# A change to a kernel

A Trainium2 kernel in raw Bass. Each change is traced through the code before it is run; then its result is given, and at the end why.

## The inputs

The reference program's inputs, by name, type and shape:

~~~text
x: float32 [8, 256, 128]
cond_64: float32 [8, 64]
mask_BxS_bf1: bool [8, 256]
L0_cond_g_norm: float32 [128]
L0_cond_Wq: float32 [128, 1024]
L0_cond_Wkv: float32 [128, 128]
L0_cond_q_scale: float32 [64]
L0_cond_k_scale: float32 [64]
L0_cond_null_attn_bias: float32 [16]
L0_cond_w0: float32 [1, 128]
L0_cond_b0: float32 [128]
L0_cond_g0: float32 [128]
L0_cond_w1: float32 [128, 128]
L0_cond_b1: float32 [128]
L0_cond_g1: float32 [128]
L0_cond_w2: float32 [128, 16]
L0_cond_b2: float32 [16]
L0_cond_Wout: float32 [1024, 128]
L0_cond_g_out: float32 [128]
L0_ffn_clip_x: float32 [1]
L0_ffn_clip_down: float32 [1]
L0_ffn_w_gate: float32 [352, 128]
L0_ffn_w_up: float32 [352, 128]
L0_ffn_w_down: float32 [128, 352]
~~~

## The kernel

This version passes the check below. Parts that the changes do not touch are left out, as marked.

~~~python
from contextlib import ExitStack
import concourse.bass as bass
from concourse import mybir
F32 = mybir.dt.float32
F32R = mybir.dt.float32r
BF16 = mybir.dt.bfloat16
I8 = mybir.dt.int8
I32 = mybir.dt.int32
U8 = mybir.dt.uint8
U16 = mybir.dt.uint16
ALU = mybir.AluOpType
ACT = mybir.ActivationFunctionType
AX = mybir.AxisListType
P = 128
B, N, C = 8, 256, 128
H, D = 16, 64
HP = H // 2
I = 352
# ... lines 19 to 25 left out
KEYS1 = N + 2
KEYS0 = P + 1
KEYS = KEYS1 + KEYS0 + 1
BW = N + 2
TABW = N + P - 1
L_EXP, L_RECIP, L_NORM, L_TRANS, L_EVAC, L_VAL, L_OUT = 1, 2, 2, 5, 6, 8, 9
Q_FIRST = 4
Q_SQUARE, Q_POWER, Q_NORMALISE, Q_TRANS, Q_SPLIT = 1, 2, 3, 4, 5
FLUSH = 16
class Step:
    def __init__(self, b, parity, h, kind="loop"):
        self.b, self.parity, self.h, self.kind = b, parity, h, kind
        self.live = kind != "flush"
        self.next = (b + 1, 1 - parity) if kind in ("loop", "first") else None
        self.prev = (b - 1, 1 - parity) if kind != "first" else None
    def head(self, lag):
        h = self.h - lag
        if h >= 0:
            return (self.b * H + h, self.parity, h) if self.live else None
        return ((self.b - 1) * H + h + H, 1 - self.parity, h + H) if self.kind != "first" else None
    def quarter(self, lag):
        h = self.h - lag - Q_FIRST
        if h % 4 or not (self.next if h >= 0 else self.kind in ("loop", "last")):
            return None
        n, parity = self.next if h >= 0 else (self.b, self.parity)
        q = h % H // 4
        return 4 * n + q, q, parity
    def pair(self, lag):
        h = self.h - lag
        return self.b * HP + h // 2 if h >= 0 else (self.b - 1) * HP + (h + H) // 2
# ... lines 56 to 58 left out
def over_batches(eng, step):
    for h in range(H):
        step(Step(0, 0, h, "first"))
    with eng.Fori(0, (B - 2) // 2) as i:
        for h in range(H):
            step(Step(2 * i + 1, 1, h))
        for h in range(H):
            step(Step(2 * i + 2, 0, h))
    for h in range(H):
        step(Step(B - 1, 1, h, "last"))
    for h in range(FLUSH):
        step(Step(B, 0, h, "flush"))
def build(nc, x, cond, mask, g_norm, Wq, Wkv, q_scale, k_scale, null_bias, w0, b0, g0, w1, b1, g1, w2, b2,
          Wout, g_out, clip_x, clip_down, w_gate, w_up, w_down, out):
    table_dram = nc.dram_tensor("relative_table", [H, TABW], F32, kind="Internal")
    with ExitStack() as ctx:
# ... lines 75 to 78 left out
        prob = sb("prob", [P, 2, H, KEYS])
        early = prob[:, 1, :, :].rearrange("p h k -> p (h k)")
        wq = early[:, 0:H * D]
        hid, hidn = (early[:, at:at + 2 * C].rearrange("p (t c) -> p t c", t=2) for at in (H * D, H * D + 2 * C))
        late = prob[:, 0, :, :].rearrange("p h k -> p (h k)")
        wrow = late[:, 0:3 * IT * P].rearrange("p (k t c) -> p k t c", k=3, t=IT)
        ident = sb("ident", [P, P])
        identb = sb("identb", [P, P], BF16)
        neghalf = sb("neghalf", [P, 16])
        X = sb("X", [P, 2 * B, C])
        gcol = sb("gcol", [P, 1])
        wqh = sb("wqh", [P, H * D], F32R)
        wql = sb("wql", [P, H * D], F32R)
        wkv = sb("wkv", [P, 2 * D])
        wout = sb("wout", [P, HP, C])
        gout = sb("gout", [P, 1])
# ... lines 95 to 99 left out
        vnull = sb("vnull", [P, HP, H])
        unull = sb("unull", [H, C])
        nb = sb("nb", [P, H])
        mask_u = sb("mask_u", [1, B * N], U8)
        mask_min = sb("mask_min", [1, 1], I32)
        mrow = sb("mrow", [P, B, KEYS], BF16)
        ones_row = sb("ones_row", [P, P], BF16)
        bias = sb("bias", [P, H, BW])
        w0b, b0b, g0b, b1b, g1b = (sb(n, [P, C]) for n in ("w0b", "b0b", "g0b", "b1b", "g1b"))
        w1s = sb("w1s", [P, C])
        w2s = sb("w2s", [P, H])
        b2c = sb("b2c", [H, 1])
        pos_i = sb("pos_i", [P, 2], I32)
        pos = sb("pos", [P, 2])
        hidT = sb("hidT", [P, N])
        table = sb("table", [H, TABW])
# ... lines 116 to 130 left out
        xn = sb("xn", [P, 2, C])
        xTh = [sb(f"xTh{i}", [P, N], F32R) for i in range(2)]
        xTl = [sb(f"xTl{i}", [P, N], F32R) for i in range(2)]
        xTr = sb("xTr", [P, N])
        kv = sb("kv", [P, 2, 2 * D])
# ... lines 136 to 139 left out
        kz = sb("kz", [P, 2, P])
        kT = [sb(f"kT{i}", [P, KEYS1]) for i in range(2)]
# ... lines 142 to 145 left out
        qT = [sb(f"qT{i}", [P, HP, N]) for i in range(2)]
        score = sb("score", [P, 4, KEYS])
        negmax = sb("negmax", [P, 2, H, 2])
        rowsum = sb("rowsum", [P, 2, H, 2])
        rrow = sb("rrow", [P, 2, H, 2])
        pT = sb("pT", [P, 4, 3 * P])
        oT = sb("oT", [P, 2, HP, N])
        pnT = sb("pnT", [H, N])
        ost = sb("ost", [P, 2, 6])
        omv = sb("omv", [P, 2, 2])
        ors = sb("ors", [P, 2])
        yn = sb("yn", [P, 2, C])
        yT = sb("yT", [P, B * N])
        ymax = sb("ymax", [P, B])
# ... lines 160 to 163 left out
        spare_o = oT[:, :, :, :].rearrange("p a k n -> p (a k n)")
        words = B * N // 4
# ... lines 166 to 173 left out
        spare = prob[:, :, :, :].rearrange("p a h k -> p (a h k)")
        hT = spare[:, 0:IT * B * N].rearrange("p (f n) -> p f n", f=IT)
        res = spare[:, IT * B * N:(IT + 1) * B * N].rearrange("p (t c) -> p t c", c=C)
        hmax = sb("hmax", [P, 4 * IT])
        last_gate, last_up = (spare[:, IT * B * N + 1024 * a:IT * B * N + 1024 * (a + 1)]
                              .rearrange("p (a n) -> p a n", a=2) for a in range(2))
        sds = sb("sds", [P, C])
# ... lines 181 to 190 stand in the diff
        ld_x0, ld_x, ld_proj, ld_mlp0, ld_mlp, ld_rows, ld_misc, ld_wout, ld_ffn = (sem(n) for n in (
            "ld_x0", "ld_x", "ld_proj", "ld_mlp0", "ld_mlp", "ld_rows", "ld_misc", "ld_wout", "ld_ffn"))
        table_out, stored = sem("table_out"), sem("stored")
        ld_bias = [sem(f"ld_bias{k}") for k in range(4)]
        consts = sem("consts")
# ... lines 196 to 204 left out
        xT_done, xT_ready, xT_low, kv_done, kv_ready = (sem(n) for n in (
            "xT_done", "xT_ready", "xT_low", "kv_done", "kv_ready"))
        w_pad, unull_done, unull_ready, vnull_ready, sig_exp = (sem(n) for n in (
            "w_pad", "unull_done", "unull_ready", "vnull_ready", "sig_exp"))
        wq_high, wq_low, ld_w1 = sem("wq_high"), sem("wq_low"), sem("ld_w1")
        k_n2, k_clamp, k_rk, kz_ready, kT_done, kT_ready = (sem(n) for n in (
            "k_n2", "k_clamp", "k_rk", "kz_ready", "kT_done", "kT_ready"))
        q_done, q_sq, q_n2, q_clamp, q_rq, q_norm, qT_done, qT_ready = (sem(n) for n in (
            "q_done", "q_sq", "q_n2", "q_clamp", "q_rq", "q_norm", "qT_done", "qT_ready"))
        s_done, scored, exped, inverted, normed = (sem(n) for n in (
            "s_done", "scored", "exped", "inverted", "normed"))
        pT_done, pT_ready, o_done, oT_ready = (sem(n) for n in ("pT_done", "pT_ready", "o_done", "oT_ready"))
        n_done, n_ready, y_done, y_stat, y_aggr, y_eps, y_rstd, y_norm, yT_done, yT_ready, y_max = (sem(n) for n in (
            "n_done", "n_ready", "y_done", "y_stat", "y_aggr", "y_eps", "y_rstd", "y_norm", "yT_done", "yT_ready",
# ... lines 219 to 234 left out
        def _(sp):
# ... lines 236 to 240 left out
            for dst, src in ((gcol[:, :], col(g_norm)), (wkv[:, :], Wkv), (wq[:, :], Wq),
# ... lines 242 to 247 left out
            for k in range(4):
                for blk in range(2):
                    toeplitz = bass.AP(table_dram, 4 * k * TABW + blk * P, [[1, P], [TABW, 4], [1, P]])
                    sp.dma_start(bias[:, 4 * k:4 * k + 4, blk * (P + 1) + 1:(blk + 1) * (P + 1)], toeplitz)\
                      .then_inc(ld_bias[k], 16)
            for dst, src in ((vcol[0:D, :], col(cond[1])), (vcol[D:P, :], col(cond[1])), (gout[:, :], col(g_out)),
# ... lines 254 to 270 left out
        def _(pool):
            pool.memset(ident[:, :], 0.0).then_inc(consts, 1)
# ... lines 273 to 275 left out
            pool.affine_select(out=ident[:, :], in_=ident[:, :], compare_op=ALU.not_equal, fill=1.0, base=0,
# ... lines 277 to 282 left out
            def power(src, dst, n, width, before, clamped, done, eps):
                before()
                if eps:
                    pool.tensor_scalar(src, src, EPS, 1.0, ALU.add, ALU.mult).then_inc(clamped, 1)
# ... lines 287 to 299 left out
            def y_power(m):
                power(omv[:, :, 1], ors[:, :], m, 2, lambda: held(pool, y_aggr, 2 * (m + 1), pool_passed),
# ... lines 302 to 310 left out
            mlp_power(1)
            pool.dma_start(wout[:, :, :], Wout.rearrange("(k p) c -> p k c", p=P)).then_inc(ld_wout, 16)
            k_power(0)
            pool.wait_ge(ld_rows, 16 * 2)
            pool.tensor_copy(bias[:, :, 0:1], nb[:, :].unsqueeze(2)).then_inc(null_column, 1)
# ... lines 316 to 322 stand in the diff
                    q_power(c, q)
                if head := s.head(L_NORM):
                    g, par, h = head
                    held(pool, inverted, g + 1, pool_passed)
                    for t, cols in ((1, slice(0, KEYS1)), (0, slice(KEYS1, KEYS1 + KEYS0))):
                        pool.tensor_scalar(prob[:, par, h, cols], prob[:, par, h, cols], rrow[:, par, h, t:t + 1],
                                           1.0, ALU.mult, ALU.mult).then_inc(normed, 1)
                if s.kind == "last" and s.h == 10:
                    pool.wait_ge(n_done, s.b)
                    pool.memset(wrow[:, 0:2, IT - 1, :], 0.0).then_inc(w_pad, 1)
                    pool.memset(wrow[:, 2, IT - 1, IL:P], 0.0).then_inc(w_pad, 1)
                if s.next and s.h == 0:
                    x_power(s.next[0])
                if s.prev and s.h == 12:
                    y_power(s.prev[0])
            over_batches(pool, step)
            def over_partitions(k):
                pool.wait_ge(f_v, 1 + 4 * k)
                pool.partition_all_reduce(gmax[:, k:k + 1], amax[:, k:k + 1], P,
                                          bass.bass_isa.ReduceOp.absmax).then_inc(f_p, 1)
            over_partitions(0)
            for k in range(4):
                pool.wait_ge(last_ready, 2 * (k + 1))
                pool.tensor_tensor(hT[:, IT - 1, 512 * k:512 * k + 512], last_gate[:, k % 2, :], last_up[:, k % 2, :],
                                   ALU.mult).then_inc(last_done, 1)
            over_partitions(1)
            for k in range(3):
                pool.wait_ge(scaled, k + 1)
                pool.tensor_tensor(res[:, 4 * k:4 * k + 4, :], res[:, 4 * k:4 * k + 4, :], X[:, 4 * k:4 * k + 4, :],
                                   ALU.add).then_inc(res_ready, 1)
        @block.scalar
        def _(act):
# ... lines 355 to 376 stand in the diff
                act.activation(sq[:, :, :], ps[:, :].rearrange("p (h d) -> p h d", d=D), ACT.Square).then_inc(q_sq, 1)
            def mlp_silu(layer, meanwhile):
                act.wait_ge(mlp_v, 5 + 4 * layer)
                act.activation(hid[:, :, :], hidn[:, :, :], ACT.Silu).then_inc(mlp_a, 1)
                meanwhile()
                act.wait_ge(mlp_t, 2 * layer + 1)
                act.copy(hidT[:, :], bank[0][:, 0:N]).then_inc(mlp_a, 1)
            act.wait_ge(consts, 2)
            act.activation(table_load[:, 0:1], neghalf[:, 0:1], ACT.Silu)
# ... lines 386 to 400 stand in the diff
            def ffn_weights(h):
                if h in (11, 12, 13):
                    k = h - 11
                    act.wait_ge(w_t, k + 1)
                    act.copy(wT[:, k, :, :], score_ps[k % 2][:, 0:IT * P].rearrange("p (t c) -> p t c", t=IT))\
                       .then_inc(w_a, 1)
                if h == 14:
                    act.wait_ge(w_t, 4)
                    act.copy(sdrow[:, :], score_ps[1][:, 0:C]).then_inc(w_a, 1)
            def step(s):
                if head := s.head(L_EVAC):
                    g, par, h = head
                    act.wait_ge(pT_done, g + 1)
                    pair = s.pair(L_EVAC)
                    if not isinstance(pair, int) or pair > 1:
                        act.wait_ge(o_done, pair - 1)
                    act.copy(pT[:, h % 4, :], trans_ps[h % 2][:, 0:3 * P]).then_inc(pT_ready, 1)
# ... lines 418 to 434 stand in the diff
                        act.wait_ge(ld_misc, 16 * 5)
# ... lines 436 to 445 stand in the diff
                        act.wait_ge(scored, 2 * g + (1 if t else 2))
                        act.activation(prob[:, par, h, cols], score[:, h % 4, cols], ACT.Exp, scale=-1.0,
                                       bias=negmax[:, par, h, t:t + 1],
                                       accum_out=rowsum[:, par, h, t:t + 1]).then_inc(exped, 1)
            over_batches(act, step)
            act.activation(table_load[:, 2:3], neghalf[:, 0:1], ACT.Silu)
            for k in range(4):
                for f in range(IT):
# ... lines 454 to 462 left out
                    else:
                        if k > 1:
                            act.wait_ge(last_done, k - 1)
                        if k < 2:
                            cols = slice(512 * (k + 2), 512 * (k + 2) + 512)
                            act.wait_ge(x8, k + 3)
                            act.copy(xqb[:, cols], xq[:, cols]).then_inc(xq_ready, 1)
                        act.activation(last_gate[:, k % 2, :], gate_ps[f][:, :], ACT.Silu,
                                       scale=sgu[:, 0, f:f + 1]).then_inc(last_ready, 1)
                        act.activation(last_up[:, k % 2, :], up_ps[f][:, :], ACT.Copy,
                                       scale=sgu[:, 1, f:f + 1]).then_inc(last_ready, 1)
            for k in range(4):
                for f in range(IT):
                    act.wait_ge(h8, k * IT + f + 1)
# ... lines 477 to 497 stand in the diff
                    pe.wait_ge(q_norm, c)
                for xx, ww in ((xTh, wqh), (xTh, wql), (xTl, wqh)):
                    last = pe.matmul(ps[:, :], xx[par][:, P * (q % 2):P * (q % 2) + P],
                                     ww[:, 512 * (q // 2):512 * (q // 2) + 512], start=xx is xTh and ww is wqh,
                                     stop=xx is xTl)
                last.then_inc(q_done, 1)
            def qT_make(c):
                pe.wait_ge(q_norm, c + 1)
                if not isinstance(c, int) or c > 0:
                    pe.wait_ge(qT_ready, c)
                for k in range(4):
                    head_pair = qn[:, 2 * k:2 * k + 2, :].rearrange("p a d -> p (a d)")
                    last = pe.transpose(qT_ps[:, k * P:k * P + P], head_pair, ident[:, :])
                last.then_inc(qT_done, 1)
            def mlp_turn(layer):
                pe.wait_ge(mlp_a, 2 * layer + 1)
                for t in range(2):
                    last = pe.transpose(bank[0][:, t * P:t * P + P], hid[:, t, :], ident[:, :])
                last.then_inc(mlp_t, 1)
                pe.wait_ge(mlp_a, 2 * layer + 2)
            pe.wait_ge(consts, 3)
            pe.wait_ge(ld_w1, 16)
            mlp_turn(0)
# ... lines 521 to 529 stand in the diff
            pe.wait_ge(kv_ready, 1)
            pe.wait_ge(null_v, 2)
            pe.transpose(misc[:, 0:P], kz[:, 0, :], ident[:, :]).then_inc(null_t, 1)
            mlp_turn(1)
            pe.wait_ge(ld_mlp, 16 * 4)
# ... lines 535 to 541 stand in the diff
            pe.wait_ge(mask_ready, 1)
            least = pe.value_load(mask_min[:, :])
            qT_make(1)
            pe.wait_ge(mlp_v, 11)
            def ffn_weights(h):
                if h in (10, 11, 12):
                    k = h - 10
                    pe.wait_ge(w_v, 3 + k)
                    pe.wait_ge(scored, 2 * B * H)
                    if k > 1:
                        pe.wait_ge(w_a, k - 1)
                    for t in range(IT):
                        last = pe.matmul(score_ps[k % 2][:, t * P:t * P + P], wintb[:, k, t, :], identb[:, :],
                                         start=True, stop=True)
                    last.then_inc(w_t, 1)
                if h == 13:
                    pe.wait_ge(w_a, 2)
# ... lines 559 to 570 stand in the diff
                    k = s.h // 2
                    if s.h == 0:
                        pe.wait_ge(kT_ready, s.b + 1)
                        pe.wait_ge(qT_ready, 4 * s.b + 2)
                    if s.h == HP:
                        pe.wait_ge(qT_ready, 4 * s.b + 4)
                    if not isinstance(g, int) or g > 1:
                        pe.wait_ge(scored, 2 * g)
                    if masked:
                        for a in range(2):
                            pe.matmul(score_ps[a][:, 0:KEYS1 + KEYS0], ones_row[:, :], mrow[:, s.b, 0:KEYS1 + KEYS0],
                                      start=True, stop=True)
                    for t, at, c0 in ((1, 0, 0), (0, KEYS1, P + 1)):
                        for a in range(2):
                            rows = slice(a * D, a * D + D)
                            product = pe.matmul(score_ps[a][:, at:at + KEYS1 - c0],
                                                qT[s.parity][rows, k, t * P:t * P + P], kT[s.parity][rows, c0:KEYS1],
# ... lines 588 to 603 stand in the diff
                    if not isinstance(g, int) or g > 1:
                        pe.wait_ge(pT_ready, g - 1)
# ... lines 606 to 611 stand in the diff
                    if h == 1:
                        pe.wait_ge(v_ready, (s.b if s.h >= L_VAL else s.b - 1) + 1)
                    pair = s.pair(L_VAL)
                    if not isinstance(pair, int) or pair > 0:
                        pe.wait_ge(oT_ready, pair)
                    for blk, c0, c1, i0 in ((1, 0, N, 0), (0, N, N + P, P)):
                        for a in range(2):
                            last = pe.matmul(val_ps[a * D:a * D + D, i0:N], val[par][:, blk, :],
# ... lines 620 to 681 stand in the diff
            with pe.Else():
                over_batches(pe, lambda s: step(s, False))
            pe.wait_ge(w_a, 4)
            for k in range(4):
                pe.wait_ge(xq_ready, k + 1)
                for f in range(IT):
# ... lines 688 to 690 left out
                    elif k:
# ... lines 692 to 714 left out
        def _(dve):
            def x_stats(n):
                for t in range(2):
                    dve.bn_stats(stat[:, t, :], X[:, 2 * n + t, :]).then_inc(x_stat, 1)
# ... lines 719 to 721 left out
            def x_normalise(n):
                dve.wait_ge(x_rstd, n + 1)
                dve.wait_ge(x_aggr, 2 * (n + 1))
                for t in range(2):
                    dve.tensor_scalar(xn[:, t, :], X[:, 2 * n + t, :], mv[:, t, 0:1], rstd[:, t:t + 1],
                                      ALU.subtract, ALU.mult).then_inc(x_norm, 1)
            def xT_split_low(n, par):
                dve.wait_ge(xT_ready, 2 * (n + 1))
                dve.tensor_tensor(xTl[par][:, :], xTr[:, ::-1], xTh[par][:, :].bitcast(F32),
                                  ALU.subtract).then_inc(xT_low, 1)
            def k_norm2(n):
                dve.wait_ge(kv_ready, n + 1)
                for t in range(2):
                    dve.tensor_tensor_reduce(ksq[:, t, :], kv[:, t, 0:D], kv[:, t, 0:D], 1.0, 0.0,
                                             ALU.mult, ALU.add, kn2[:, t:t + 1]).then_inc(k_n2, 1)
            def k_scale_out(src, t):
                dst = kz[:, t, :].rearrange("p (a r) -> p a r", r=D)
                return dve.scalar_tensor_tensor(dst, src.unsqueeze(1).broadcast_to([P, 2, D]), rk[:, t:t + 1],
                                                qks[:, :].unsqueeze(1).broadcast_to([P, 2, D]), ALU.mult, ALU.mult)
            def k_normalise(n):
                dve.wait_ge(k_rk, n + 1)
                for t in range(2):
                    last = k_scale_out(kv[:, t, 0:D], t)
# ... lines 745 to 748 left out
            def q_normalise(c, q, ps):
                dve.wait_ge(q_rq, c + 1)
                if not isinstance(c, int) or c > 0:
                    dve.wait_ge(qT_done, c)
                dve.tensor_tensor(qn[:, :, :], ps[:, :].rearrange("p (h d) -> p h d", d=D),
                                  rq[:, q, :].unsqueeze(2).broadcast_to([P, 8, D]), ALU.mult).then_inc(q_norm, 1)
            def qT_evac(c, q, par):
                dve.wait_ge(qT_done, c + 1)
                dve.tensor_copy(qT[par][:, 4 * (q // 2):4 * (q // 2) + 4, P * (q % 2):P * (q % 2) + P],
                                qT_ps[:, :].rearrange("p (k i) -> p k i", k=4)).then_inc(qT_ready, 1)
            def mlp_norm(k, g, meanwhile):
                layer = k // 4
                dve.wait_ge(mlp_v, k)
                for t in range(2):
                    last = dve.bn_stats(mst[:, t, :], hid[:, t, :])
# ... lines 764 to 770 left out
                for t in range(2):
                    last = dve.tensor_scalar(hidn[:, t, :], hid[:, t, :], mmv[:, t, 0:1], mrs[:, t:t + 1],
                                             ALU.subtract, ALU.mult)
                last.then_inc(mlp_v, 1)
                dve.wait_ge(mlp_v, k + 2)
                dve.tensor_tensor(hidn[:, :, :], hidn[:, :, :], g[:, :].unsqueeze(1).broadcast_to([P, 2, C]),
                                  ALU.mult).then_inc(mlp_v, 1)
# ... lines 778 to 781 left out
            for t in range(2):
                last = dve.scalar_tensor_tensor(hid[:, t, :], w0b[:, :], pos[:, t:t + 1], b0b[:, :], ALU.mult, ALU.add)
# ... lines 784 to 791 left out
            dve.tensor_scalar(wkv[:, :], wkv[:, :], gcol[:, 0:1], None, ALU.mult).then_inc(proj_ready, 1)
            dve.tensor_tensor_reduce(ksq[:, 0, :], condk[:, :], condk[:, :], 1.0, 0.0, ALU.mult, ALU.add,
                                     kn2[:, 0:1]).then_inc(null_v, 1)
            dve.tensor_scalar(wq[:, :], wq[:, :], gcol[:, 0:1], None, ALU.mult).then_inc(proj_ready, 1)
# ... lines 796 to 798 left out
            dve.tensor_tensor(hid[:, :, :], bank[1][:, 0:N].rearrange("p (t c) -> p t c", t=2),
# ... lines 800 to 805 left out
            dve.scalar_tensor_tensor(qks[:, :], qs[:, :], SCALE, ks[:, :], ALU.mult, ALU.mult).then_inc(proj_ready, 1)
            dve.wait_ge(consts, 8)
            dve.tensor_copy(identb[:, :], ident[:, :]).then_inc(mlp_v, 1)
# ... lines 809 to 813 left out
            mask_v = mask_u[:, :].rearrange("p (b n) -> p b n", b=B)
            dve.tensor_scalar(mrow[0:1, :, KEYS1 + 1:KEYS1 + P + 1], mask_v[:, :, ::-1][:, :, P:N], 1.0, -NEG,
                              ALU.subtract, ALU.mult).then_inc(mask_ready, 1)
            dve.wait_ge(mlp_t, 4)
            dve.tensor_scalar(table[:, P - 1:TABW], bank[1][0:H, 0:N], b2c[:, 0:1], None, ALU.add).then_inc(mlp_v, 1)
# ... lines 819 to 823 left out
            dve.sem_inc(yT_ready, 1)
# ... lines 825 to 829 left out
            keys1 = mrow[0:1, :, 0:KEYS1].rearrange("p b (t k) -> p b t k", t=2)[:, :, :, 1:P + 1]
            dve.tensor_scalar(keys1, mask_v[:, :, ::-1].rearrange("p b (t k) -> p b t k", t=2), 1.0, -NEG,
                              ALU.subtract, ALU.mult).then_inc(mask_ready, 1)
            def ffn_weights(h):
                if h == 0:
                    dve.wait_ge(ld_ffn, 16 * 5)
                    dve.tensor_reduce(wmax[:, 0:2, :], wrow[:, 0:2, :, :], AX.X, ALU.max,
                                      apply_absolute_value=True).then_inc(w_v, 1)
                if h == 1:
                    dve.tensor_reduce(wmax[:, 2, 0:1], wrow[:, 2, :, :].rearrange("p t c -> p (t c)"), AX.X, ALU.max,
                                      apply_absolute_value=True).then_inc(w_v, 1)
                    dve.wait_ge(w_v, 2)
                    dve.tensor_copy(wmax[:, 2, 1:IT], wmax[:, 2, 0:1].broadcast_to([P, IT - 1])).then_inc(ffn_w, 1)
                    dve.wait_ge(ffn_w, 1)
                    dve.tensor_scalar(wsc[:, :, :], wmax[:, :, :], 1.0 / QMAX, 1e-30, ALU.mult,
                                      ALU.max).then_inc(ffn_w, 1)
                    dve.wait_ge(ffn_w, 2)
                    dve.reciprocal(winv[:, :, :], wsc[:, :, :]).then_inc(ffn_w, 1)
                if h in (2, 3, 4):
                    k = h - 2
                    dve.wait_ge(ffn_w, 3)
                    dve.tensor_tensor(wint[:, k, :, :], wrow[:, k, :, :],
                                      winv[:, k, :].unsqueeze(2).broadcast_to([P, IT, P]), ALU.mult).then_inc(ffn_w, 1)
                    dve.wait_ge(ffn_w, 4 + k)
                    dve.tensor_copy(wintb[:, k, :, :], wint[:, k, :, :]).then_inc(w_v, 1)
                if h == 4:
                    dve.tensor_copy(wrow[:, 2, 0, :], wsc[:, 2, 0:1].broadcast_to([P, P])).then_inc(w_v, 1)
            def null_values():
                dve.wait_ge(ld_misc, 16 * 5)
                dve.wait_ge(consts, 8)
                for a in range(2):
                    dst = vnull[a * D:a * D + D, :, :].rearrange("p k h -> p (k h)")[:, a::H + 2]
                    dve.tensor_copy(dst, vcol[a * D:a * D + D, 0:1].broadcast_to([D, HP])).then_inc(vnull_ready, 1)
            dve.wait_ge(null_column, 1)
            def step(s):
                if s.h % 2 == 0 and (head := s.head(L_OUT)):
                    g, par, h = head
                    pair = s.pair(L_OUT)
                    dve.wait_ge(o_done, pair + 1)
                    dve.tensor_copy(oT[:, par, h // 2, :], val_ps[:, 0:N]).then_inc(oT_ready, 1)
                if s.live:
                    g = s.b * H + s.h
                    if s.kind == "first" and s.h % 4 == 0:
                        dve.wait_ge(ld_bias[s.h // 4], 16 * 2)
                    held(dve, s_done, g + 1, dve_passed)
                    ps, par, slot = score_ps[s.h % 2], s.parity, s.h % 4
                    for t, c0, w in ((1, 0, KEYS1), (0, KEYS1, KEYS0)):
                        dve.tensor_tensor_reduce(score[:, slot, c0:c0 + w], ps[:, c0:c0 + w], bias[:, s.h, 0:w],
                                                 -1.0, -3.0 * NEG, ALU.add, ALU.min,
                                                 negmax[:, par, s.h, t:t + 1]).then_inc(scored, 1)
                if head := s.head(L_RECIP):
                    g, par, h = head
                    dve.wait_ge(exped, 2 * g + 2)
                    dve.reciprocal(rrow[:, par, h, :], rowsum[:, par, h, :]).then_inc(inverted, 1)
                if s.next:
                    n, _ = s.next
                    if s.h == 0:
                        if s.kind == "first":
                            dve.wait_ge(ld_x, 16)
                        x_stats(n)
                    if s.h == 1:
# ... lines 891 to 915 stand in the diff
                    q_norm2(c, q)
                if quarter := s.quarter(Q_NORMALISE):
                    c, q, _ = quarter
                    q_normalise(c, q, q_ps)
                if quarter := s.quarter(Q_SPLIT):
                    qT_evac(*quarter)
                if s.kind == "first":
# ... lines 923 to 928 left out
                        null_values()
                if (s.kind == "last" and s.h == 14) or (s.kind == "flush" and s.h in (1, 3, 5, 7)):
                    ffn_weights(0 if s.live else (s.h + 1) // 2)
                if s.prev:
# ... lines 933 to 939 stand in the diff
                                          apply_absolute_value=True).then_inc(y_max, 1)
            over_batches(dve, step)
            def scales(k):
                dve.wait_ge(f_p, k + 1)
                dve.scalar_tensor_tensor(asc[:, k:k + 1], sig[:, k:k + 1], 1.0 / QMAX, gmax[:, k:k + 1], ALU.mult,
                                         ALU.mult).then_inc(f_v, 1)
# ... lines 946 to 959 left out
            dve.wait_ge(y_max, B)
            dve.tensor_reduce(amax[:, 0:1], ymax[:, :], AX.X, ALU.max).then_inc(f_v, 1)
            scales(0)
            for k in range(4):
                cols = slice(512 * k, 512 * k + 512)
                dve.tensor_scalar(xq[:, cols], yT[:, cols], ainv[:, 0:1], None, ALU.mult).then_inc(x8, 1)
                if k == 0:
                    dve.tensor_scalar(sgu[:, :, :], wsc[:, 0:2, :], asc[:, 0:1], None, ALU.mult).then_inc(f_v, 1)
# ... lines 968 to 971 left out
            for k in range(4):
                for f in range(IT - 1):
                    n = k * (IT - 1) + f
                    dve.wait_ge(gate_ready, n + 1)
                    dve.scalar_tensor_tensor(hT[:, f, 512 * k:512 * k + 512], up_ps[f][:, :], sgu[:, 1, f:f + 1],
                                             gate[:, n % 2, :], ALU.mult, ALU.mult).then_inc(h_ready, 1)
# ... lines 978 to 986 left out
            def h_quantise(k):
                for f in range(IT):
                    cols = slice(512 * k, 512 * k + 512)
                    dve.tensor_scalar(hq[:, f, cols], hT[:, f, cols], ainv[:, 1:2], None, ALU.mult).then_inc(h8, 1)
            def down_scale(k):
                dve.wait_ge(down_done, k + 1)
                dve.tensor_tensor(res[:, 4 * k:4 * k + 4, :], down_ps[k % 2][:, :].rearrange("p (j c) -> p j c", j=4),
                                  sds[:, :].unsqueeze(1).broadcast_to([P, 4, C]), ALU.mult).then_inc(scaled, 1)
            h_quantise(0)
            dve.tensor_scalar(sds[:, :], sdrow[:, :], asc[:, 1:2], None, ALU.mult).then_inc(f_v, 1)
# ... lines 997 to 1003 left out
            for j in range(4):
                dve.wait_ge(down_done, 3 + j + 1)
                dve.tensor_tensor(res[:, 12 + j, :], last_down_ps[j][:, 0:P], sds[:, :], ALU.mult).then_inc(scaled, 1)
# ... lines 1007 to 1012 left out
_OUTS = [((B, N, C), 'float32')]
def kernel(**inputs):
# ... lines 1015 to 1020 left out
    for name in _INS:
        a = _np.ascontiguousarray(inputs[name])
        arrays[f"in_{name}_dram"] = a
        args.append(nc.dram_tensor(f"in_{name}_dram", a.shape, _mybir.dt.from_np(a.dtype), kind="ExternalInput").ap())
    for i, (shape, dtype) in enumerate(_OUTS):
        dt = _mybir.dt.from_np(_np.dtype(dtype))
        args.append(nc.dram_tensor(f"out_{i}_dram", shape, dt, kind="ExternalOutput").ap())
# ... lines 1028 to 1031 left out
~~~

## The check

Each version is built for the chip and then run in the instruction-level simulator with its race detector on. The run must end, and the outputs must be finite and agree with the reference within bounds. A version can fail by a data race, a semaphore race, a deadlock, NaN or inf, wrong values, a read of memory that it has not written, or a refusal by the build. The simulator fills memory that was never written with NaN and refuses most reads of bytes that still belong to an earlier tile.

## Change 1, to the kernel above

~~~diff
--- before.py
+++ after.py
@@ -181,10 +181,9 @@
         bank = [ctx.enter_context(nc.psum_tensor(f"bank{i}", [P, 512], F32)) for i in range(8)]
         score_ps, trans_ps = bank[0:2], bank[2:4]
         val_ps, q_ps, qT_ps, misc = bank[4], bank[5], bank[6], bank[7]
-        def y_out(s, t):
-            return q_ps[:, 0:P] if t and s.kind == "flush" else misc[:, t * P:t * P + P]
-        def null_out(s):
-            return qT_ps[0:H, 0:N] if s.kind == "flush" else misc[0:H, N:2 * N]
+        def y_out(t):
+            return misc[:, t * P:t * P + P]
+        null_out = qT_ps[0:H, N:2 * N]
         gate_ps, up_ps, down_ps = bank[0:3], bank[3:6], bank[6:8]
         last_down_ps = bank[2:6]
         q_ps0 = [bank[i] for i in (5, 2, 3, 4)]
@@ -316,7 +315,7 @@
             for q in range(4):
                 q_power(q, q)
             def step(s):
-                if s.next and s.h == 5:
+                if s.next and s.h == 8:
                     k_power(s.next[0])
                 if quarter := s.quarter(Q_POWER):
                     c, q, _ = quarter
@@ -355,22 +354,22 @@
             for dst, src in ((w0b[:, :], row(w0[0])), (b0b[:, :], row(b0)), (g0b[:, :], row(g0))):
                 act.dma_start(dst, src).then_inc(ld_mlp0, 16)
             act.dma_start(w1s[:, :], w1).then_inc(ld_w1, 16)
-            def xT_evac(n, par):
+            def xT_evac(n, par, ps):
                 act.wait_ge(xT_done, n + 1)
-                act.copy(xTh[par][:, :], misc[:, 0:N]).then_inc(xT_ready, 1)
-                act.copy(xTr[:, :], misc[:, 0:N][:, ::-1]).then_inc(xT_ready, 1)
-            def kv_evac(n):
+                act.copy(xTh[par][:, :], ps[:, 0:N]).then_inc(xT_ready, 1)
+                act.copy(xTr[:, :], ps[:, 0:N][:, ::-1]).then_inc(xT_ready, 1)
+            def kv_evac(n, ps):
                 act.wait_ge(kv_done, n + 1)
-                act.copy(kv[:, :, :], misc[:, N:2 * N].rearrange("p (t c) -> p t c", t=2)).then_inc(kv_ready, 1)
+                act.copy(kv[:, :, :], ps[:, 0:N].rearrange("p (t c) -> p t c", t=2)).then_inc(kv_ready, 1)
             def v_copy(n, par):
                 if not isinstance(n, int) or n > 1:
                     act.wait_ge(o_done, HP * (n - 1))
                 act.wait_ge(kv_ready, n + 1)
                 act.copy(val[par][:, :, :], kv[:, :, D:2 * D]).then_inc(v_ready, 1)
-            def kT_evac(n, par):
+            def kT_evac(n, par, ps):
                 act.wait_ge(kT_done, n + 1)
                 act.copy(kT[par][:, :].rearrange("p (b k) -> p b k", b=2)[:, :, 1:P + 1],
-                         misc[:, 0:N].rearrange("p (b k) -> p b k", b=2)).then_inc(kT_ready, 1)
+                         ps[:, 0:N].rearrange("p (b k) -> p b k", b=2)).then_inc(kT_ready, 1)
             def q_square(c, ps):
                 act.wait_ge(q_done, c + 1)
                 act.wait_ge(q_n2, c) if not isinstance(c, int) or c > 0 else None
@@ -386,15 +385,15 @@
             mlp_silu(0, lambda: None)
             act.wait_ge(proj_ready, 2)
             act.copy(wqh[:, :], wq[:, :]).then_inc(wq_high, 1)
-            xT_evac(0, 0)
-            kv_evac(0)
+            xT_evac(0, 0, misc)
+            kv_evac(0, bank[6])
             mlp_silu(1, lambda: q_square(0, q_ps0[0]))
             act.activation(table_load[:, 1:2], neghalf[:, 0:1], ACT.Exp)
             act.wait_ge(null_t, 1)
             for par in range(2):
                 act.copy(kT[par][:, 0:KEYS1:P + 1], misc[:, 0:2]).then_inc(null_a, 1)
             q_square(1, q_ps0[1])
-            kT_evac(0, 0)
+            kT_evac(0, 0, misc)
             v_copy(0, 0)
             for q in range(2):
                 q_square(q + 2, q_ps0[q + 2])
@@ -418,17 +417,17 @@
                 if s.next:
                     n, par = s.next
                     if s.h == 3:
-                        xT_evac(n, par)
-                    if s.h == 4:
-                        kv_evac(n)
-                    if s.h == 8:
-                        kT_evac(n, par)
+                        xT_evac(n, par, qT_ps)
+                    if s.h == 7:
+                        kv_evac(n, qT_ps)
+                    if s.h == 11:
+                        kT_evac(n, par, qT_ps)
                     if s.h == 10:
                         v_copy(n, par)
                 if quarter := s.quarter(Q_SQUARE):
                     q_square(quarter[0], q_ps)
                 if s.kind == "first":
-                    if s.h == 14:
+                    if s.h == 11:
                         act.wait_ge(unull_done, 1)
                         act.copy(unull[:, :], misc[0:H, 0:C]).then_inc(unull_ready, 1)
                     if s.h == 15:
@@ -436,10 +435,10 @@
                         act.activation(sig[:, :], clips[:, :], ACT.Exp, scale=-1.0).then_inc(sig_exp, 1)
                 if s.kind == "flush":
                     ffn_weights(s.h)
-                if s.prev and s.h == 10:
+                if s.prev and s.h == 7:
                     m, _ = s.prev
                     act.wait_ge(n_done, m + 1)
-                    act.copy(pnT[:, :], null_out(s)).then_inc(n_ready, 1)
+                    act.copy(pnT[:, :], null_out).then_inc(n_ready, 1)
                 if head := s.head(L_EXP):
                     g, par, h = head
                     for t, cols in ((1, slice(0, KEYS1)), (0, slice(KEYS1, KEYS1 + KEYS0))):
@@ -477,21 +476,21 @@
                     act.copy(hqb[:, f, 512 * k:512 * k + 512], hq[:, f, 512 * k:512 * k + 512]).then_inc(hq_ready, 1)
         @block.tensor
         def _(pe):
-            def xT_make(n):
+            def xT_make(n, ps):
                 pe.wait_ge(x_norm, 2 * (n + 1))
                 for t in range(2):
-                    last = pe.transpose(misc[:, t * P:t * P + P], xn[:, t, :], ident[:, :])
+                    last = pe.transpose(ps[:, t * P:t * P + P], xn[:, t, :], ident[:, :])
                 last.then_inc(xT_done, 1)
-            def kv_make(n):
+            def kv_make(n, ps):
                 pe.wait_ge(xT_ready, 2 * (n + 1))
                 for t in range(2):
-                    last = pe.matmul(misc[:, N + t * P:N + t * P + P], xTr[:, t * P:t * P + P], wkv[:, :],
+                    last = pe.matmul(ps[:, t * P:t * P + P], xTr[:, t * P:t * P + P], wkv[:, :],
                                      start=True, stop=True)
                 last.then_inc(kv_done, 1)
-            def kT_make(n):
+            def kT_make(n, ps):
                 pe.wait_ge(kz_ready, n + 1)
                 for t in range(2):
-                    last = pe.transpose(misc[:, t * P:t * P + P], kz[:, t, :], ident[:, :])
+                    last = pe.transpose(ps[:, t * P:t * P + P], kz[:, t, :], ident[:, :])
                 last.then_inc(kT_done, 1)
             def q_make(c, q, par, ps):
                 if not isinstance(c, int) or c >= 4:
@@ -521,9 +520,9 @@
             for t in range(2):
                 last = pe.matmul(bank[1][:, t * P:t * P + P], hidT[:, t * P:t * P + P], w1s[:, :], start=True, stop=True)
             last.then_inc(mlp_t, 1)
-            xT_make(0)
+            xT_make(0, misc)
             pe.wait_ge(proj_ready, 1)
-            kv_make(0)
+            kv_make(0, bank[6])
             pe.wait_ge(wq_low, 1)
             pe.wait_ge(xT_low, 1)
             q_make(0, 0, 0, q_ps0[0])
@@ -535,7 +534,7 @@
             pe.matmul(bank[1][0:H, 0:N], w2s[:, :], hidT[:, :], start=True, stop=True).then_inc(mlp_t, 1)
             q_make(1, 1, 0, q_ps0[1])
             pe.wait_ge(null_a, 2)
-            kT_make(0)
+            kT_make(0, misc)
             q_make(2, 2, 0, q_ps0[2])
             qT_make(0)
             q_make(3, 3, 0, q_ps0[3])
@@ -559,12 +558,17 @@
                     pe.wait_ge(w_v, 6)
                     pe.matmul(score_ps[1][:, 0:C], wrow[:, 2, 0, :], ident[:, :], start=True, stop=True).then_inc(w_t, 1)
             def null_output():
-                pe.wait_ge(kT_ready, 2)
+                pe.wait_ge(kT_ready, 1)
                 pe.wait_ge(vnull_ready, 2)
                 pe.wait_ge(ld_wout, 16)
                 for k in range(HP):
                     last = pe.matmul(misc[0:H, 0:C], vnull[:, k, :], wout[:, k, :], start=k == 0, stop=k == HP - 1)
                 last.then_inc(unull_done, 1)
+            def y_products(m, par, k):
+                pe.wait_ge(oT_ready, HP * m + k + 1)
+                for t in range(2):
+                    pe.matmul(y_out(t), oT[:, par, k, t * P:t * P + P], wout[:, k, :], start=k + t == 0, stop=False,
+                              skip_group_check=True)
             def step(s, masked):
                 if s.live and s.h % 2 == 0:
                     g = s.b * H + s.h
@@ -588,16 +592,6 @@
                                                 start=not masked, stop=True, skip_group_check=True)
                             if t == 0:
                                 product.then_inc(s_done, 1)
-                if s.next and s.h == 3:
-                    n, _ = s.next
-                    if not isinstance(n, int):
-                        pe.wait_ge(yT_ready, n - 1)
-                    xT_make(n)
-                if s.prev and s.h == 15:
-                    pe.wait_ge(y_norm, 2 * (s.prev[0] + 1))
-                    for t in range(2):
-                        last = pe.transpose(misc[:, t * P:t * P + P], yn[:, t, :], ident[:, :])
-                    last.then_inc(yT_done, 1)
                 if head := s.head(L_TRANS):
                     g, par, h = head
                     pe.wait_ge(normed, 2 * g + 2)
@@ -606,6 +600,72 @@
                     for k, c0 in enumerate((KEYS1 + 1, P + 2, 1)):
                         last = pe.transpose(trans_ps[h % 2][:, k * P:k * P + P], prob[:, par, h, c0:c0 + P], ident[:, :])
                     last.then_inc(pT_done, 1)
+                if s.kind == "first":
+                    if s.h == 0:
+                        qT_make(2)
+                    if s.h == 4:
+                        pe.wait_ge(xT_ready, 4)
+                        qT_make(3)
+                    if s.h == 10:
+                        null_output()
+                if s.kind == "flush":
+                    ffn_weights(s.h)
+                if quarter := s.quarter(0):
+                    if quarter[1] == 0:
+                        pe.wait_ge(xT_low, s.next[0] + 1)
+                    q_make(*quarter, q_ps)
+                if quarter := s.quarter(Q_TRANS):
+                    if s.h == 0:
+                        pe.wait_ge(yT_ready, s.b)
+                    if s.next and s.h == 4:
+                        pe.wait_ge(xT_ready, 2 * (s.next[0] + 1))
+                    if s.h == 8:
+                        pe.wait_ge(kv_ready, s.next[0] + 1)
+                        if s.prev:
+                            pe.wait_ge(n_ready, s.prev[0] + 1)
+                    if s.h == 12:
+                        pe.wait_ge(kT_ready, s.next[0] + 1)
+                    qT_make(quarter[0])
+                if s.next:
+                    n, par = s.next
+                    if s.h == 2:
+                        pe.wait_ge(qT_ready, 4 * s.b + 3)
+                        xT_make(n, qT_ps)
+                    if s.h == 6:
+                        pe.wait_ge(qT_ready, 4 * s.b + 4)
+                        kv_make(n, qT_ps)
+                    if s.h == 10:
+                        pe.wait_ge(qT_ready, 4 * s.b + 5)
+                        kT_make(n, qT_ps)
+                if s.prev:
+                    m, par = s.prev
+                    if s.h == 6:
+                        if s.kind == "last":
+                            pe.wait_ge(qT_ready, 4 * B)
+                        if s.kind == "flush":
+                            pe.wait_ge(yT_ready, m + 1)
+                        for t, at in ((0, KEYS1), (1, 0)):
+                            last = pe.transpose(null_out[:, t * P:t * P + P], prob[:, par, :, at], ident[:, :])
+                        last.then_inc(n_done, 1)
+                    if s.h % 2 == 0 and s.h <= 10:
+                        y_products(m, par, s.h // 2 + 2)
+                    if s.h == 10:
+                        pe.wait_ge(n_ready, m + 1)
+                        for t in range(2):
+                            pe.matmul(y_out(t), pnT[:, t * P:t * P + P], unull[:, :], start=False, stop=True,
+                                      skip_group_check=True).then_inc(y_done, 1)
+                    if s.h == 14:
+                        if s.next:
+                            pe.wait_ge(qT_ready, 4 * s.b + 6)
+                        pe.wait_ge(y_norm, 2 * (m + 1))
+                        for t in range(2):
+                            last = pe.transpose(qT_ps[:, t * P:t * P + P], yn[:, t, :], ident[:, :])
+                        last.then_inc(yT_done, 1)
+                if s.live and s.h == 14:
+                    if s.kind == "first":
+                        pe.wait_ge(unull_ready, 1)
+                    y_products(s.b, s.parity, 0)
+                    y_products(s.b, s.parity, 1)
                 if s.h % 2 and (head := s.head(L_VAL)):
                     g, par, h = head
                     pe.wait_ge(pT_ready, g + 1)
@@ -620,62 +680,6 @@
                                              pT[:, (h - 1 + a) % 4, c0:c1], start=blk == 1, stop=blk == 0,
                                              skip_group_check=True)
                     last.then_inc(o_done, 1)
-                if s.kind == "first":
-                    if s.h in (1, 3):
-                        qT_make(2 + s.h // 2)
-                    if s.h == 12:
-                        null_output()
-                    if s.h == 15:
-                        pe.wait_ge(unull_ready, 1)
-                if s.kind == "flush":
-                    ffn_weights(s.h)
-                if s.next:
-                    n, par = s.next
-                    if s.h == 3:
-                        kv_make(n)
-                    if s.h == 7:
-                        kT_make(n)
-                if quarter := s.quarter(0):
-                    if quarter[1] == 0:
-                        pe.wait_ge(xT_low, s.next[0] + 1)
-                    q_make(*quarter, q_ps)
-                if quarter := s.quarter(Q_TRANS):
-                    qT_make(quarter[0])
-                if s.prev:
-                    m, par = s.prev
-                    def y_products(t, pairs):
-                        for k in pairs:
-                            pe.matmul(y_out(s, t), oT[:, par, k, t * P:t * P + P], wout[:, k, :],
-                                      start=k == 0, stop=False, skip_group_check=True)
-                    def y_null(t):
-                        pe.matmul(y_out(s, t), pnT[:, t * P:t * P + P], unull[:, :], start=False, stop=True,
-                                  skip_group_check=True).then_inc(y_done, 1)
-                    if s.h == 9:
-                        if s.next:
-                            pe.wait_ge(kT_ready, s.b + 2)
-                        elif s.live:
-                            pe.wait_ge(yT_ready, m + 1)
-                        for t, at in ((0, KEYS1), (1, 0)):
-                            last = pe.transpose(null_out(s)[:, t * P:t * P + P], prob[:, par, :, at], ident[:, :])
-                        last.then_inc(n_done, 1)
-                    if s.live and s.h in (10, 11):
-                        t = s.h - 10
-                        if t == 0:
-                            pe.wait_ge(n_ready, m + 1)
-                            pe.wait_ge(oT_ready, HP * (m + 1))
-                        y_products(t, range(HP))
-                        y_null(t)
-                    if not s.live and s.h in (1, 2, 3, 5, 7, 9):
-                        if s.h == 1:
-                            pe.wait_ge(yT_ready, m + 1)
-                        pairs = {1: (0, 1), 2: (2, 3)}.get(s.h, ((s.h + 5) // 2,))
-                        pe.wait_ge(oT_ready, HP * m + pairs[-1] + 1)
-                        for t in range(2):
-                            y_products(t, pairs)
-                    if not s.live and s.h == 10:
-                        pe.wait_ge(n_ready, m + 1)
-                        y_null(0)
-                        y_null(1)
             with pe.If(least != ALL_KEYS):
                 pe.wait_ge(mask_ready, 4)
                 over_batches(pe, lambda s: step(s, True))
@@ -891,25 +895,25 @@
                         x_normalise(n)
                     if s.h == 3:
                         xT_split_low(n, 1 - s.parity)
-                    if s.h == 6:
+                    if s.h == 9:
                         k_normalise(n)
                 if s.prev:
                     m, _ = s.prev
                     if s.h == 12:
                         dve.wait_ge(y_done, 2 * (m + 1))
                         for t in range(2):
-                            dve.bn_stats(ost[:, t, :], y_out(s, t)).then_inc(y_stat, 1)
+                            dve.bn_stats(ost[:, t, :], y_out(t)).then_inc(y_stat, 1)
                         held(dve, y_stat, 2 * (m + 1), dve_passed)
                         for t in range(2):
                             dve.bn_aggr(omv[:, t, :], ost[:, t, :]).then_inc(y_aggr, 1)
                     if s.h == 13:
                         dve.wait_ge(y_rstd, m + 1)
                         for t in range(2):
-                            dve.tensor_scalar(yn[:, t, :], y_out(s, t), omv[:, t, 0:1], ors[:, t:t + 1],
+                            dve.tensor_scalar(yn[:, t, :], y_out(t), omv[:, t, 0:1], ors[:, t:t + 1],
                                               ALU.subtract, ALU.mult).then_inc(y_norm, 1)
                 if s.next:
                     n, par = s.next
-                    if s.h == 4:
+                    if s.h == 7:
                         k_norm2(n)
                 if quarter := s.quarter(Q_SQUARE):
                     c, q, _ = quarter
@@ -933,7 +937,7 @@
                     m, _ = s.prev
                     if s.h == 15:
                         dve.wait_ge(yT_done, m + 1)
-                        dve.tensor_scalar(yT[:, bass.ds(m * N, N)], misc[:, 0:N], gout[:, 0:1], None, ALU.mult)\
+                        dve.tensor_scalar(yT[:, bass.ds(m * N, N)], qT_ps[:, 0:N], gout[:, 0:1], None, ALU.mult)\
                            .then_inc(yT_ready, 1)
                         dve.wait_ge(yT_ready, m + 2)
                         dve.tensor_reduce(ymax[:, bass.ds(m, 1)], yT[:, bass.ds(m * N, N)], AX.X, ALU.max,
~~~

### Trace

1. Hunks in order, no judgement.
- PSUM views: `y_out(t)` becomes `misc[:, t*P:t*P+P]` (bank 7). `null_out` becomes `qT_ps[0:H, N:2*N]` (bank 6, partitions 0–15, columns 256–511).
- Pool: `k_power` moves from h 5 to h 8.
- ACT: `xT_evac`, `kv_evac` and `kT_evac` take a bank. They run on `qT_ps[:, 0:N]` at h 3, 7, 11 (prologue: misc, bank 6, misc). The unull copy moves to h 11 and the pnT copy to h 7.
- PE makers: take `ps`. `null_output` waits `kT_ready` 1 at h 10.
- `y_products(m, par, k)`: both halves per pair, one `start`.
- PE step: xT, kv, kT at h 2, 6, 10; null transposes at h 6; y pairs at even h; yn transposes at h 14 into bank 6.
- DVE: `k_normalise` at h 9, `k_norm2` at h 7; y reads use `y_out(t)`; yT reads bank 6.

2. Do the y sums survive in bank 7? `start=k + t == 0` fires only for k=0, t=0. The Trainium skill's PSUM page says this clears the bits of the whole bank in the written quadrants, so t=1, k=0 with `start=False` overwrites its own columns, and later pairs add. No other matmul enters misc between h 14 and the next h 10: xT, kv, kT and null have moved to bank 6. The accumulation is sound.

3. Are the pairs present? DVE evacuates with lag 9 at even h: pair 0 at h 10, 1 at 12, 2 at 14, 3 at the next h 0, up to 7 at h 8. PE uses 0 and 1 at h 14, then k = h/2 + 2 at h 0 to 10, each after `oT_ready >= HP*m + k + 1`. For m=0, k=7 that is 8, reached at DVE step 8 of batch 1. The flush runs the same list for m=7, value 64. It closes.

4. Reuse of bank 7: DVE reads it at h 12 and 13, after `y_done` reaches 2(m+1). PE at h 14 waits `y_norm >= 2*(m+1)` before the transposes, and `y_products(s.b, s.parity, 0)` comes after that. In the first step `unull_ready` stands there instead. Ordered.

5. `null_output` now runs at h 10 and waits `kT_ready` 1. The only earlier misc tenants are prologue ones, ending with `kT_evac(0, 0, misc)`, whose increment makes the count 1. It also waits `vnull_ready` 2. The DVE step that calls `null_values()` is in left-out lines: a call at step 11 or earlier is safe, and a later one would need scores that PE issues only at h 12. That cannot be judged here.

6. Bank 6, loop step b=1, n=2, m=0.
- h 0: `qT_make(6)` waits `yT_ready` 1 (supplied by `dve.sem_inc(yT_ready, 1)`). DVE evacuates at h 1, making `qT_ready` 7.
- h 2: `xT_make` waits 4*1+3 = 7. ACT reads at h 3, making `xT_ready` 6.
- h 4: `qT_make(7)` waits `xT_ready` 2*(2+1) = 6. DVE evacuates at h 5, making `qT_ready` 8.
- h 6: `kv_make` waits 8. Then, in the same step, the null transposes follow.
- h 8: `qT_make(8)` waits `kv_ready` 3 and `n_ready` 1.
- h 10: `kT_make` waits `qT_ready` 9. h 12 waits `kT_ready` 3. h 14 waits `qT_ready` 10.
Every handover has its wait except possibly the one inside h 6.

7. What lies between kv and null at h 6? `kv_make` ends with `last.then_inc(kv_done, 1)`, having written columns 0–255 on all partitions. The next PE lines are `if s.kind == "last": pe.wait_ge(qT_ready, 4 * B)` and `if s.kind == "flush": pe.wait_ge(yT_ready, m + 1)`. Neither applies to a "loop" step. PE then issues `pe.transpose(null_out[:, t * P:t * P + P], prob[:, par, :, at], ident[:, :])` into the same bank, partitions 0–15.
ACT meanwhile waits `kv_done >= n + 1` and reads `ps[:, 0:N]` of bank 6 on all 128 partitions. It waits for `n_done` only later in that step, after `kv_evac`. PE waits for `kv_ready` only at h 8. So neither access is ordered with the other.

8. Could another ACT wait hold the read until the transposes finish? ACT step 7 begins with `act.wait_ge(pT_done, g + 1)` for head 1 (lag 6). PE transposes that head at its h 6 (lag 5), before `kv_make`. The `o_done` wait, pair − 1 = 7 for b=1, is met by value matmuls at h 5. ACT step 6 needs the score of head 5, issued at PE h 4. Nothing after the null transposes is required.
Could PE be held instead? The last wait before them is `xT_ready`, inside `kv_make`. `ld_mlp` and the like are prologue only. So the pair is free to overlap.

9. Do disjoint columns excuse it? The Trainium skill's PSUM page says a TensorE write and a ScalarE read of the same bank and 32-partition quadrant at once collide even at disjoint columns, with wrong reads as the result. Both touch quadrant 0 of bank 6. The former code put `kT_ready, s.b + 2` before the null transposes; that wait went with its removed block and only the "last" and "flush" waits replaced it. The first exposed trip is b=1, and it recurs on all six loop batches. "first" has no prev and "last" has no next.

10. Remaining places. Deadlock round the k path: PE 6 → ACT 7 → DVE 7 `k_norm2` → Pool 8 → DVE 9 → PE 10 → ACT 11 → PE 12, always forward. The y path PE 10 → DVE 12 → Pool 12 → DVE 13 → PE 14 → DVE 15 is forward too. The null transposes read prob of the previous batch: head 15 is normalised by Pool at h 1, and PE waits for it at h 4. In "last", h 14 needs no `qT_ready`, because h 6 already waited 4*B and h 10 waited `n_ready`. In "flush" at h 6, `yT_ready` B = 8 is reached by batch 6. In "first" at h 2, `qT_ready` 3 depends on a DVE evacuation in left-out lines.

11. Operands: fp32 transposes into 16 partitions of a PSUM bank are the same form as before, and ACT and DVE read PSUM legally. No new memory is read before a write: `pnT` follows `n_done`, and yT follows `yT_done`.

12. Weighing: data, counts and accumulation bits hold where printed. The one defect is the PE null write beside ACT's kv read in bank 6, unordered on every loop batch. It should be reported as a PSUM bank conflict. The doubt is whether the two happen to be judged by actual overlap in time, since ACT may be running late, plus the unseen DVE lines, which could deadlock. The forecast is a data race.

Verdict before the run: it fails with a data race (chance of passing: 27 in 100).

### Result

The version failed with a data race.

~~~text
PsumBankConflict: PSUM bank conflict (core 0): Activation READ(bank6) and the earlier PE WRITE(bank6) both use PSUM bank 6, partitions 0-31, and nothing orders them: the earlier instruction is PE instruction #233 and engine Activation is only synchronized with PE instructions through #231.
Prior Instruction I-3523 :  PE Matmult out=[dt.float32@bank6_set+384:[[512, 16], [1, 128]]] in=[dt.float32@ident_set:[[128, 128], [1, 128]], dt.float32@prob_set:[[12416, 128], [388, 16]]] start_tensor_calc=True stop_tensor_calc=True is_transpose=True tile_size=(128, 32) tile_position=(0, 0)  update:S[n_done]++1
Current Instruction I-976 : ACT TensorCopy wait:S[kv_done]>=R[Activation_tmp_893] out=[dt.float32@kv_set:[[256, 128], [1, 256]]] in=[dt.float32@bank6_set:[[512, 128], [1, 256]]]  update:S[kv_ready]++1
~~~

## Trying a fix

Steps 7 and 9 found it: PE #233, the `n_done` transpose, writes `null_out` in bank 6 while Activation, synchronized only through #231 by `kv_done`, reads for `kv`. A repair must place the null write before `kv_done`, still after `qT_evac`'s read.

~~~diff
--- before.py
+++ after.py
@@ -632,7 +632,4 @@
                         pe.wait_ge(qT_ready, 4 * s.b + 3)
                         xT_make(n, qT_ps)
-                    if s.h == 6:
-                        pe.wait_ge(qT_ready, 4 * s.b + 4)
-                        kv_make(n, qT_ps)
                     if s.h == 10:
                         pe.wait_ge(qT_ready, 4 * s.b + 5)
@@ -641,6 +638,6 @@
                     m, par = s.prev
                     if s.h == 6:
-                        if s.kind == "last":
-                            pe.wait_ge(qT_ready, 4 * B)
+                        if s.live:
+                            pe.wait_ge(qT_ready, 4 * s.b + 4)
                         if s.kind == "flush":
                             pe.wait_ge(yT_ready, m + 1)
@@ -662,4 +659,7 @@
                             last = pe.transpose(qT_ps[:, t * P:t * P + P], yn[:, t, :], ident[:, :])
                         last.then_inc(yT_done, 1)
+                if s.next and s.h == 6:
+                    pe.wait_ge(qT_ready, 4 * s.b + 4)
+                    kv_make(s.next[0], qT_ps)
                 if s.live and s.h == 14:
                     if s.kind == "first":
~~~

PE now issues the null transposes before `kv_make`, so `kv_done` covers both writes, and the disjoint columns keep both results. In the last batch 4 * s.b + 4 equals 4 * B. `kv_make` now follows the h 6 `y_products`, whose `oT_ready` count comes from DVE step 4, so no cycle forms. `qT_make` at h 8 still waits for both reads. The remaining risk is a later fault in left-out lines that this first conflict hid. Chance of passing: 86 in 100.

The patched version passed the check.

The run confirms the new order in the simulator; no chip ran the patched version. It cures the fault: `kv_done` now follows both null transposes. "A repair must place the null write before `kv_done`" is too strong: a PE wait on `kv_ready` before those transposes would also order them. The h 6 `y_products` now precede `kv_make`, so their overlap with ACT's `kv` read is given up. The three edits ran only together.

## Why change 1 failed

The deciding rule is in the PSUM page and the message: a TensorE write and a ScalarE read of one bank and quadrant need ordering even at disjoint columns. The page says such reads mostly return wrong data, so a chip is exposed to harm whenever the two overlap; not run.

Before the change, the `kT_ready` wait in loop steps protected these lines: ACT raises that count in `kT_evac`, which it runs after `kv_evac`.

The trace in hindsight. The forecast was right. Step 7 decided it, step 8 ruled out other ordering, and step 9 gave the bank rule; these three hold.

Steps 5 and 10 rested on left-out DVE lines; the patched version leaves those lines alone and passes, which settles their deadlock doubt in the simulator. Step 12's doubt about timing is settled by "nothing orders them".

To carry over. When a change packs two tenants into one PSUM bank at disjoint columns and they share a 32-partition quadrant, check that the semaphore releasing the reader of the first is raised after the other tenant's PE write there, or that PE waits for that reader before that write. Either order may also come through other waits.
